# A change to a kernel

A Trainium2 kernel in Tile for eight cores. Each change is traced through the code before it is run; then its result is given, and at the end why.

## The inputs

From the reference program:

~~~python
kernel_name = 'mk_xattn_ffn_d1_seqx_r4_a4951e'
~~~

The reference program's inputs, by name, type and shape, before any split over the cores:

~~~text
x: bfloat16 [32, 112, 512]
ctx_512: bfloat16 [32, 375, 128]
L0_xattn_Wq: bfloat16 [512, 512]
L0_xattn_Wkv_expand: bfloat16 [1024, 128]
L0_xattn_Wout: bfloat16 [512, 512]
L0_ffn_gate_w: bfloat16 [8, 512]
L0_ffn_expert_fc1: bfloat16 [8, 352, 512]
L0_ffn_expert_fc2: bfloat16 [8, 352, 512]
L0_ffn_expert_proj: bfloat16 [8, 512, 352]
L0_ffn_shared_fc1: bfloat16 [1408, 512]
L0_ffn_shared_fc2: bfloat16 [1408, 512]
L0_ffn_shared_proj: bfloat16 [512, 1408]
L0_ffn_shared_gate_w: bfloat16 [1, 512]
~~~

## The kernel

This version passes the check below.

~~~python
import contextlib
import concourse.bass as bass
from concourse import mybir
from concourse.libnrt import PhysicalAddress, get_dma_mask_from_physical, logical_to_physical_core_id
BF = mybir.dt.bfloat16
F32 = mybir.dt.float32
U32 = mybir.dt.uint32
ACT = mybir.ActivationFunctionType
ALU = mybir.AluOpType
AX = mybir.AxisListType
CAP = 160
FULL = 448
NB = 4
S = 112
D8 = ("core_a", "core_b", "hbm")
def input_shard_spec():
    return {
        "x": (D8, None, None),
        "ctx_512": (D8, None, None),
        "L0_ffn_expert_fc1": (D8, None, None),
        "L0_ffn_expert_fc2": (D8, None, None),
        "L0_ffn_expert_proj": (None, D8, None),
        "L0_ffn_shared_fc1": (D8, None),
        "L0_ffn_shared_fc2": (D8, None),
        "L0_ffn_shared_proj": (D8, None),
    }
def kernel(tc, ins, outs):
    nc = tc.nc
    x, ctx = ins["x"], ins["ctx_512"]
    Wq, Wkv, Wout = ins["L0_xattn_Wq"], ins["L0_xattn_Wkv_expand"], ins["L0_xattn_Wout"]
    gw, sgw = ins["L0_ffn_gate_w"], ins["L0_ffn_shared_gate_w"]
    ef1, ef2, ep = ins["L0_ffn_expert_fc1"], ins["L0_ffn_expert_fc2"], ins["L0_ffn_expert_proj"]
    sf1, sf2, sp = ins["L0_ffn_shared_fc1"], ins["L0_ffn_shared_fc2"], ins["L0_ffn_shared_proj"]
    out = outs[0]
    xs_d = nc.dram_tensor("xs_d", [8 * FULL, 512], BF)
    o_d = nc.dram_tensor("o_d", [8 * FULL, 512], BF)
    cnt = [0]
    def evac(o, i):
        cnt[0] += 1
        if cnt[0] % 2:
            nc.scalar.copy(o, i)
        else:
            nc.vector.tensor_copy(o, i)
    with (
        tc.sbuf_pool(name="const", bufs=1) as cp,
        tc.sbuf_pool(name="wts", bufs=1) as wp,
        tc.psum_pool(name="ps", bufs=8) as pp,
        contextlib.ExitStack() as stack,
    ):
        def mmtile(shape, dt=F32):
            return pp.tile(shape, dt, name="mm", tag="mm", bufs=8)
        evA = wp.tile([128, 8, 2, 4, 176], BF, name="evA")
        evB = wp.tile([128, 8, 2, 4, 352], BF, name="evB")
        evC = wp.tile([128, 8, 4, 3, 2, 64], BF, name="evC")
        evD = wp.tile([128, 8, 11, 64], BF, name="evD")
        evL = wp.tile([128, 2, 4, 3, 128], BF, name="evL")
        ident = cp.tile([128, 128], BF, name="ident")
        ones = cp.tile([128, 128], BF, name="ones")
        triu = cp.tile([S, S], BF, name="triu")
        iota8 = cp.tile([S, 8], F32, name="iota8")
        iotaE = cp.tile([S, 8], F32, name="iotaE")
        xsb = cp.tile([S, NB, 512], BF, name="xsb")
        gwT = cp.tile([128, 4, 9], BF, name="gwT")
        oh = cp.tile([S, NB, 2, 8], F32, name="oh")
        msel = cp.tile([S, NB, 8], BF, name="msel")
        top = cp.tile([S, NB, 8], F32, name="top")
        tix = cp.tile([S, NB, 8], U32, name="tix")
        tixf = cp.tile([S, NB, 2], F32, name="tixf")
        lg = cp.tile([S, NB, 9], F32, name="lg")
        pos = cp.tile([S, NB, 8], F32, name="pos")
        jk = cp.tile([S, NB, 2, 8], F32, name="jk")
        slf = cp.tile([S, NB, 2], F32, name="slf")
        exw = cp.tile([S, NB, 8], F32, name="exw")
        es = cp.tile([S, NB, 1], F32, name="es")
        wts = cp.tile([S, NB, 2], F32, name="wts")
        sig = cp.tile([S, NB, 1], F32, name="sig")
        slot = cp.tile([S, NB, 2], U32, name="slot")
        halfc = cp.tile([S, 2], F32, name="halfc")
        nc.vector.memset(halfc[:], -0.5)
        def rstd_of(stat_in, n, pool, tag, bufs=1):
            st = pool.tile([S, n, 6], F32, name="st" + tag, bufs=bufs)
            mv = pool.tile([S, n, 2], F32, name="mv" + tag, bufs=bufs)
            rs = pool.tile([S, n, 1], F32, name="rs" + tag, bufs=bufs)
            for i in range(n):
                nc.vector.bn_stats(st[:, i, :], stat_in[i])
                nc.vector.bn_aggr(mv[:, i, :], st[:, i, :])
            nc.gpsimd.tensor_scalar_add(rs[:], mv[:, :, 1:2], 1e-5)
            nc.gpsimd.tensor_tensor(rs[:, :, 0], rs[:, :, 0], halfc[:, 0:n], ALU.pow)
            return mv, rs
        if True:
            stack2 = stack.enter_context(contextlib.ExitStack())
            ap = stack2.enter_context(tc.sbuf_pool(name="attn", bufs=1))
            ctxT = ap.tile([128, FULL], BF, name="ctxT")
            wkT = ap.tile([128, 1024], BF, name="wkT")
            woT = ap.tile([128, 4, 512], BF, name="woT")
            qT = ap.tile([128, 4, FULL], BF, name="qT")
            kT = ap.tile([128, 4, FULL], BF, name="kT")
            vv = ap.tile([S, NB, 16, 33], BF, name="vv")
            E = ap.tile([128, 16, S], BF, name="E")
            mask4 = ap.tile([S, 1, S], BF, name="mask4")
            Mt = [ap.tile([S, 128], BF, name="Mt%d" % b) for b in range(NB)]
            mp = stack.enter_context(tc.sbuf_pool(name="mid", bufs=1, side="right", reuse_waits="tile"))
            wq2 = mp.tile([128, 2, 4, 512], BF, name="wq2", tag="tx")
            xnT = mp.tile([128, 4, FULL], BF, name="xnT", tag="txn")
            rawB = mp.tile([88, 2, 4, 512], BF, name="rawB", tag="ths", padded_shape=[128, 2, 4, 616])
            wor = mp.tile([128, 4, 512], BF, name="wor", tag="two")
            sp_ = stack2.enter_context(tc.sbuf_pool(name="start", bufs=1))
            stack.enter_context(tc.manual_schedule())
            def raw(shape, name):
                return sp_.tile(shape, BF, name=name)
            wqr, wqT = wq2[:, 0], wq2[:, 1]
            ctxr = raw([S, NB, 128], "ctxr")
            wkr = raw([128, 8, 128], "wkr")
            xns = [sp_.tile([S, 512], BF, name="xn", tag="xn", bufs=4) for b in range(NB)]
            rawA = raw([88, 2, 2, 512], "rawA")
            mnA = raw([128, 2, 4, 176], "mnA")
            gr = sp_.tile([S, 512], BF, name="gr", tag="xn", bufs=4)
            rawC = raw([128, 4, 352], "rawC")
            rawD = raw([128, 4, 128], "rawD")
            rawE = raw([64, 8, 48], "rawE")
            rawF = raw([64, 3, 8, 16], "rawF")
            mnB = raw([128, 2, 4, 352], "mnB")
            mnC = raw([128, 4, 3, 2, 64], "mnC")
            mnD = raw([128, 11, 64], "mnD")
            xv = x[:, :, :].rearrange("b p c -> p b c")
            wqv = Wq[:, :].rearrange("(k p) c -> p k c", p=128)
            nc.sync.dma_start(out=xsb[:, 0:2], in_=xv[:, 0:2])
            nc.scalar.dma_start(out=wkr[:], in_=Wkv[:, :].rearrange("(k p) c -> p k c", p=128))
            nc.sync.dma_start(out=ctxr[:], in_=ctx[:, 0:S, :].rearrange("b p c -> p b c"))
            nc.scalar.dma_start(out=wqr[:, :, 0:256], in_=wqv[:, :, 0:256])
            nc.sync.dma_start(out=xsb[:, 2:4], in_=xv[:, 2:4])
            nc.scalar.dma_start(out=wqr[:, :, 256:512], in_=wqv[:, :, 256:512])
            nc.sync.dma_start(out=rawA[:, 0], in_=sf1[:, :].rearrange("(k p) c -> p k c", p=88))
            nc.sync.dma_start(out=rawA[:, 1], in_=sf2[:, :].rearrange("(k p) c -> p k c", p=88))
            for f, wsrc in enumerate((ef1, ef2)):
                nc.sync.dma_start(out=rawB[:, f], in_=wsrc[0, :, :].rearrange("(k p) c -> p k c", p=88))
            nc.sync.dma_start(out=wor[:], in_=Wout[:, :].rearrange("(k p) c -> p k c", p=128))
            for e2 in range(2):
                nc.sync.dma_start(out=rawC[64 * e2:64 * e2 + 64],
                                  in_=ep[:, :, :].rearrange("(a t) c f -> t c a f", t=2)[e2])
            spv = sp[:, :].rearrange("c (r f) -> c r f", r=8)
            nc.sync.dma_start(out=rawD[0:64], in_=spv[:, 0:4, 0:128])
            nc.sync.dma_start(out=rawD[64:128], in_=spv[:, 4:8, 0:128])
            nc.sync.dma_start(out=rawE[:], in_=spv[:, :, 128:176])
            nc.sync.dma_start(out=gr[0:8, :], in_=gw[:, :])
            nc.sync.dma_start(out=gr[8:9, :], in_=sgw[:, :])
            nc.vector.memset(ones[:], 1.0)
            nc.gpsimd.affine_select(out=ident[:], in_=ones[:], pattern=[[-1, 128]], compare_op=ALU.is_equal,
                                    fill=0.0, base=0, channel_multiplier=1)
            wt = mmtile([128, 512])
            for _ in range(32):
                nc.tensor.matmul(wt[:, 0:128], ones[:], ones[:], start=True, stop=True)
            nc.vector.memset(mnD[:], 0.0)
            nc.vector.memset(mask4[:], 0.0)
            nc.vector.memset(E[:], 0.0)
            nc.vector.memset(vv[:, :, :, 32:33], 1.0)
            nc.gpsimd.affine_select(out=mask4[:], in_=mask4[:], pattern=[[0, 1], [-1, S]], compare_op=ALU.is_ge,
                                    fill=-1e30, base=0, channel_multiplier=1)
            cc_block = contextlib.ExitStack()
            cc = cc_block.enter_context(tc.collective(replica_groups=[list(range(8))],
                                                      shared_outs=[evA[:], evB[:], evC[:], evD[:]], sems=4))
            def send(i, ev, o, m):
                cc.remote_dma_broadcast_einops(o, m, remote_sem=cc.sems[i], repeat="R p f -> S p R f")
                cc.wait_inc(cc.sems[i], 16, acquire=[ev[:]])
            for p in range(2):
                mv, rs = rstd_of([xsb[:, 2 * p, :], xsb[:, 2 * p + 1, :]], 2, sp_, "1_%d" % p)
                for i in range(2):
                    b = 2 * p + i
                    nc.vector.tensor_scalar(xns[b][:], xsb[:, b, :], mv[:, i, 0:1], rs[:, i, :], ALU.subtract, ALU.mult)
            for b in range(NB):
                nc.gpsimd.tensor_copy(Mt[b][:, 0:S], mask4[:, 0, :])
            nc.gpsimd.affine_select(out=E[:], in_=E[:], pattern=[[0, 16], [-1, S]], compare_op=ALU.not_equal,
                                    fill=1.0, base=0, channel_multiplier=1)
            nc.gpsimd.affine_select(out=E[:], in_=E[:], pattern=[[-1, 16], [0, S]], compare_op=ALU.not_equal,
                                    fill=1.0, base=-S, channel_multiplier=1)
            def tr_half(src, dst, h, copy):
                t = mmtile([128, 1024], BF)
                for c2 in range(2):
                    cc_ = h * 2 + c2
                    for k in range(4):
                        o = c2 * 512 + k * 128
                        nc.tensor.transpose(t[:, o:o + 128], src[:, k, cc_ * 128:cc_ * 128 + 128], ident[:])
                copy(dst[:, 2 * h:2 * h + 2, :].rearrange("p a b -> p (a b)"), t[:])
            t = mmtile([128, 1024], BF)
            for k in range(8):
                nc.tensor.transpose(t[:, k * 128:k * 128 + 128], wkr[:, k, :], ident[:])
            nc.scalar.copy(wkT[:], t[:])
            t = mmtile([128, 1024], BF)
            for b in range(NB):
                nc.tensor.transpose(t[:, b * S:b * S + S], ctxr[:, b, :], ident[0:S, 0:S])
            nc.scalar.copy(ctxT[:], t[:, 0:448])
            tr_half(wqr, wqT, 0, nc.scalar.copy)
            tr_half(wqr, wqT, 1, nc.scalar.copy)
            for g in range(4):
                t = mmtile([128, 512])
                nc.tensor.matmul(t[:, 0:448], wkT[:, g * 128:g * 128 + 128], ctxT[:], start=True, stop=True)
                nc.vector.tensor_copy(kT[:, g, :], t[:, 0:448])
            def xn_t(b):
                t = mmtile([128, 1024], BF)
                for c in range(4):
                    nc.tensor.transpose(t[:, c * S:c * S + S], xns[b][:, c * 128:c * 128 + 128], ident[0:S, 0:S])
                nc.scalar.copy(xnT[:, :, b * S:(b + 1) * S], t[:, 0:448].rearrange("p (a q) -> p a q", a=4))
            xn_t(0)
            xn_t(1)
            for f in range(2):
                t = mmtile([128, 1024], BF)
                for c in range(4):
                    for k in range(2):
                        o = c * 176 + k * 88
                        nc.tensor.transpose(t[:, o:o + 88], rawA[:, f, k, c * 128:c * 128 + 128], ident[0:88, 0:88])
                (nc.vector.tensor_copy if f else nc.scalar.copy)(mnA[:, f].rearrange("p a b -> p (a b)"), t[:, 0:704])
            send(0, evA, evA[:].rearrange("p r a b c -> p r (a b c)"), mnA[:].rearrange("p a b c -> p (a b c)"))
            xn_t(2)
            xn_t(3)
            for g in range(4):
                t = mmtile([128, 512])
                for c in range(4):
                    nc.tensor.matmul(t[:, 0:448], wqT[:, c, g * 128:g * 128 + 128], xnT[:, c, :], start=c == 0, stop=c == 3)
                nc.scalar.mul(qT[:, g, :], t[:, 0:448], 1.0 / (32.0 ** 0.5))
            def fill_v(b):
                t = mmtile([S, 512])
                nc.tensor.matmul(t[:], ctxT[:, b * S:b * S + S], wkT[:, 512:1024], start=True, stop=True)
                nc.scalar.copy(vv[:, b, :, 0:32], t[:].rearrange("p (h d) -> p h d", h=16))
            nc.gpsimd.affine_select(out=triu[:], in_=ones[0:S, 0:S], pattern=[[1, S]], compare_op=ALU.is_gt,
                                    fill=0.0, base=0, channel_multiplier=-1)
            nc.gpsimd.iota(iota8[:], [[1, 8]], base=0, channel_multiplier=0, allow_small_or_imprecise_dtypes=True)
            nc.gpsimd.iota(iotaE[:], [[FULL, 8]], base=0, channel_multiplier=0, allow_small_or_imprecise_dtypes=True)
            nc.gpsimd.tensor_copy(rawF[:].rearrange("p l r i -> p r l i"), rawE[:].rearrange("p r (l i) -> p r l i", l=3))
            for k in range(2):
                nc.sync.dma_start(
                    out=xs_d[:, :].rearrange("(e r) c -> e r c", e=8)[:, 80 * k:80 * k + 80, :].rearrange("e p c -> p e c"),
                    in_=mnD[0:80].rearrange("p a b -> p (a b)")[:, 0:512].rearrange("p (o c) -> p o c", o=1).to_broadcast([80, 8, 512]))
            def fill_b(f, h):
                def go():
                    t = mmtile([128, 1024], BF)
                    for c2 in range(2):
                        c = h * 2 + c2
                        for k in range(4):
                            o = c2 * 352 + k * 88
                            nc.tensor.transpose(t[:, o:o + 88], rawB[:, f, k, c * 128:c * 128 + 128], ident[0:88, 0:88])
                    nc.scalar.copy(mnB[:, f, 2 * h:2 * h + 2, :].rearrange("p a b -> p (a b)"), t[:, 0:704])
                    if f == 1 and h == 1:
                        send(1, evB, evB[:].rearrange("p r a b c -> p r (a b c)"), mnB[:].rearrange("p a b c -> p (a b c)"))
                return go
            def fill_c(h):
                def go():
                    t = mmtile([128, 1024], BF)
                    for a2_ in range(2):
                        a = h * 2 + a2_
                        for ch in range(3):
                            o = a2_ * 384 + ch * 128
                            b0 = (0, 128, 224)[ch]
                            nc.tensor.transpose(t[:, o:o + 128], rawC[:, a, b0:b0 + 128], ident[:])
                    nc.vector.tensor_copy(mnC[:, 2 * h:2 * h + 2].rearrange("p a b c d -> p (a b c d)"), t[:, 0:768])
                    nc.vector.memset(mnC[0:32, 2 * h:2 * h + 2, 2, :, :], 0.0)
                    if h == 1:
                        send(2, evC, evC[:].rearrange("p r a b c d -> p r (a b c d)"), mnC[:].rearrange("p a b c d -> p (a b c d)"))
                return go
            def fill_d():
                t = mmtile([128, 1024], BF)
                for j in range(4):
                    nc.tensor.transpose(t[:, j * 128:j * 128 + 128], rawD[:, j, :], ident[:])
                for l in range(3):
                    nc.tensor.transpose(t[:, 512 + l * 64:576 + l * 64], rawF[:, l].rearrange("p r i -> p (r i)"), ident[0:64, 0:64])
                tv = t[:, 0:512].rearrange("p (j h c) -> p j h c", j=4, h=2)
                nc.scalar.copy(mnD[:, 0:4, :], tv[:, :, 0, :])
                nc.scalar.copy(mnD[:, 4:8, :], tv[:, :, 1, :])
                nc.scalar.copy(mnD[:, 8:11, :], t[:, 512:704].rearrange("p (l c) -> p l c", l=3))
                send(3, evD, evD[:].rearrange("p r a b -> p r (a b)"), mnD[:].rearrange("p a b -> p (a b)"))
            def fill_g():
                t = mmtile([128, 1024], BF)
                for c in range(4):
                    nc.tensor.transpose(t[:, c * 16:c * 16 + 9], gr[0:9, c * 128:c * 128 + 128], ident[0:9, 0:9])
                nc.scalar.copy(gwT[:], t[:, 0:64].rearrange("p (c n) -> p c n", c=4)[:, :, 0:9])
            fills = [fill_b(0, 0), fill_b(0, 1), fill_b(1, 0), fill_b(1, 1),
                     lambda: tr_half(wor, woT, 0, nc.scalar.copy), lambda: tr_half(wor, woT, 1, nc.vector.tensor_copy),
                     fill_c(0), fill_c(1), fill_d, fill_g]
            def fill():
                if fills:
                    fills.pop(0)()
            a2 = stack2.enter_context(tc.sbuf_pool(name="att2", bufs=2))
            MTs, PTs, AOs, AOTs, nrm = {}, {}, {}, {}, {}
            def toks(b):
                return slice(b * S, (b + 1) * S)
            def st_a(b):
                for t2 in range(2):
                    sps = [mmtile([S, 512]) for jj in range(2)]
                    for jj in range(2):
                        nc.tensor.matmul(sps[jj][:, 0:448], ident[0:S, 0:S], mask4[:].to_broadcast([S, 4, S]),
                                         start=True, stop=False, skip_group_check=True)
                    for g in range(4):
                        for jj in range(2):
                            r = slice(32 * (2 * t2 + jj), 32 * (2 * t2 + jj) + 32)
                            nc.tensor.matmul(sps[jj][:, g * S:g * S + S], qT[r, g, toks(b)], kT[r, g, toks(b)],
                                             start=False, stop=g == 3, skip_group_check=True)
                    for jj in range(2):
                        c0 = S + 8 * t2 + 4 * jj
                        nc.vector.tensor_reduce(
                            out=Mt[b][:, c0:c0 + 4],
                            in_=sps[jj][:, 0:448].rearrange("p (g k) -> p g k", g=4),
                            axis=AX.X, op=ALU.max, negate=True)
            def st_bt(b):
                t = mmtile([128, 1024], BF)
                nc.tensor.transpose(t[:, 0:S], Mt[b][:], ident[0:S, 0:S])
                MTs[b] = a2.tile([128, S], BF, name="MT", bufs=3)
                nc.scalar.copy(MTs[b][:], t[:, 0:S])
            def st_be(b):
                PT = PTs[b] = a2.tile([S, 16, S], BF, name="PT", bufs=3)
                for t2 in range(2):
                    sps = [mmtile([S, 512]) for jj in range(2)]
                    for jj in range(2):
                        for g in range(4):
                            h = (2 * t2 + jj) * 4 + g
                            nc.tensor.matmul(sps[jj][:, g * S:g * S + S], E[:, h, :], MTs[b][:],
                                             start=g == 0, stop=False, skip_group_check=True)
                    for g in range(4):
                        for jj in range(2):
                            r = slice(32 * (2 * t2 + jj), 32 * (2 * t2 + jj) + 32)
                            nc.tensor.matmul(sps[jj][:, g * S:g * S + S], kT[r, g, toks(b)], qT[r, g, toks(b)],
                                             start=False, stop=g == 3, skip_group_check=True)
                    for jj in range(2):
                        j = 2 * t2 + jj
                        nc.scalar.activation(PT[:, 4 * j:4 * j + 4, :].rearrange("p g q -> p (g q)"),
                                             sps[jj][:, 0:448], ACT.Exp)
            def st_c(b):
                AO = AOs[b] = a2.tile([S, 16, 32], BF, name="AO", bufs=3)
                for hf in range(2):
                    t = mmtile([S, 512])
                    tv = t[:, 0:264].rearrange("p (h d) -> p h d", h=8)
                    for h8 in range(8):
                        h = hf * 8 + h8
                        hp = (h % 4) * 4 + h // 4
                        nc.tensor.matmul(tv[:, h8, :], PTs[b][:, hp, :], vv[:, b, h, :], start=True, stop=True,
                                         skip_group_check=True)
                    rc = a2.tile([S, 8, 1], F32, name="rc")
                    nc.vector.reciprocal(rc[:], tv[:, :, 32:33])
                    nc.vector.tensor_tensor(AO[:, hf * 8:hf * 8 + 8, :], tv[:, :, 0:32], rc[:].to_broadcast([S, 8, 32]), ALU.mult)
            def st_dt(b):
                t = mmtile([128, 1024], BF)
                for g in range(4):
                    nc.tensor.transpose(t[:, g * S:g * S + S], AOs[b][:, 4 * g:4 * g + 4, :], ident[0:S, 0:S])
                AOTs[b] = a2.tile([128, 4, S], BF, name="AOT")
                nc.scalar.copy(AOTs[b][:], t[:, 0:448].rearrange("p (a q) -> p a q", a=4))
            def st_dw(b):
                t = mmtile([S, 512])
                for g in range(4):
                    nc.tensor.matmul(t[:], AOTs[b][:, g, :], woT[:, g, :], start=g == 0, stop=g == 3)
                nc.vector.tensor_tensor(x2[:, b, :], t[:], xsb[:, b, :], ALU.add)
                mv, rs = rstd_of([x2[:, b, :]], 1, a2, "2_%d" % b, 1)
                nrm[b] = (mv, rs)
            def st_dn(b):
                mv, rs = nrm[b]
                nc.vector.tensor_scalar(xn2s[b], x2[:, b, :], mv[:, 0, 0:1], rs[:, 0, :], ALU.subtract, ALU.mult)
            def st_et(b):
                t = mmtile([128, 1024], BF)
                for c in range(4):
                    nc.tensor.transpose(t[:, c * S:c * S + S], xn2s[b][:, c * 128:c * 128 + 128], ident[0:S, 0:S])
                nc.scalar.copy(xn2T[:, :, toks(b)], t[:, 0:448].rearrange("p (a q) -> p a q", a=4))
            def st_er(b):
                t = mmtile([S, 512])
                for c in range(4):
                    nc.tensor.matmul(t[:, 0:9], xn2T[:, c, toks(b)], gwT[:, c, :], start=c == 0, stop=c == 3)
                nc.vector.tensor_copy(lg[:, b, :], t[:, 0:9])
                nc.vector.max(top[:, b, :], lg[:, b, 0:8])
                nc.vector.max_index(tix[:, b, :], top[:, b, :], lg[:, b, 0:8])
            scat = []
            def route_a(p):
                bs = slice(2 * p, 2 * p + 2)
                nc.vector.tensor_copy(tixf[:, bs, :], tix[:, bs, 0:2])
                for k in range(2):
                    nc.vector.tensor_tensor(oh[:, bs, k, :], tixf[:, bs, k:k + 1].to_broadcast([S, 2, 8]),
                                            iota8[:].rearrange("p (o e) -> p o e", o=1).to_broadcast([S, 2, 8]), ALU.is_equal)
                nc.vector.tensor_tensor(msel[:, bs, :], oh[:, bs, 0, :], oh[:, bs, 1, :], ALU.add)
            def route_b(p):
                bs = slice(2 * p, 2 * p + 2)
                t = mmtile([S, 512])
                for i in range(2):
                    b = 2 * p + i
                    for bb in range(b + 1):
                        nc.tensor.matmul(t[:, 8 * i:8 * i + 8], triu[:] if bb == b else ones[0:S, 0:S], msel[:, bb, :],
                                         start=bb == 0, stop=bb == b, skip_group_check=True)
                nc.vector.tensor_tensor(pos[:, bs, :], t[:, 0:16].rearrange("p (b e) -> p b e", b=2),
                                        iotaE[:].rearrange("p (o e) -> p o e", o=1).to_broadcast([S, 2, 8]), ALU.add)
                for k in range(2):
                    nc.vector.tensor_tensor(jk[:, bs, k, :], oh[:, bs, k, :], pos[:, bs, :], ALU.mult)
                nc.vector.tensor_reduce(out=slf[:, bs, :], in_=jk[:, bs], axis=AX.X, op=ALU.add)
                nc.vector.tensor_copy(slot[:, bs, :], slf[:, bs, :])
                for b in (2 * p, 2 * p + 1):
                    for k in range(2):
                        ins_ = nc.gpsimd.indirect_dma_start(out=xs_d[:, :], out_offset=bass.IndirectOffsetOnAxis(ap=slot[:, b, k:k + 1], axis=0),
                                                            in_=xn2s[b], in_offset=None)
                        ins_ = getattr(ins_, "ins", ins_)
                        for o_ in scat:
                            tc.declare_no_dep(ins_, o_, reason="the scatters write distinct rows")
                        scat.append(ins_)
            def left_fc():
                for f in range(2):
                    for c in range(4):
                        nc.gpsimd.tensor_copy(evL[:, f, c].rearrange("p l (r i) -> p r l i", r=8),
                                              evA[:, :, f, c, 128:176].rearrange("p r (l i) -> p r l i", l=3))
            def shared_fc(pool, j, th):
                n = th.stop - th.start
                ts = [mmtile([128, 512]) for f in range(2)]
                for f in range(2):
                    for c in range(4):
                        nc.tensor.matmul(ts[f][:, 0:n], evA[:, j, f, c, 0:128] if j < 8 else evL[:, f, c, j - 8, :], xn2T[:, c, th],
                                         start=c == 0, stop=c == 3)
                sl = pool.tile([128, 224], BF, name="sl", bufs=2)
                nc.scalar.activation(sl[:, 0:n], ts[0][:, 0:n], ACT.Silu)
                nc.vector.tensor_tensor(hs[:, j, th], ts[1][:, 0:n], sl[:, 0:n], ALU.mult)
            ALLT, H0, H1 = slice(0, 448), slice(0, 224), slice(224, 448)
            def S0(n=1):
                for _ in range(n):
                    shared_fc(a2, *sh.pop(0))
            sh = [(j, H0) for j in range(11)] + [(j, H1) for j in range(11)]
            st_a(0); fill(); fill_v(0); st_a(1); fill(); st_bt(0); fill_v(1); fill(); st_a(2); st_be(0); fill_v(2); st_bt(1); fill(); st_a(3); st_be(1)
            st_c(0); fill(); fill_v(3); st_bt(2); st_dt(0); fill(); fill()
            x2 = mp.tile([S, NB, 512], F32, name="x2", tag="tx")
            xn2T = mp.tile([128, 4, FULL], BF, name="xn2T", tag="txn")
            hs = mp.tile([128, 11, FULL], BF, name="hs", tag="ths")
            xn2a = mp.tile([128, 4, 512], BF, name="xn2a", tag="two")
            xn2s = [xn2a[0:S, b, :] for b in range(NB)]
            st_be(2); st_dw(0); left_fc(); fill(); st_bt(3); st_c(1); st_dt(1); fill(); st_dn(0); st_be(3); st_dw(1); st_et(0); fill(); st_c(2); st_dt(2); st_dn(1); st_dw(2); st_et(1); st_er(0); st_c(3); st_dt(3)
            st_dn(2); st_dw(3); st_er(1)
            route_a(0)
            while fills:
                fill()
            cc_block.close()
            S0(); st_dn(3); S0(); route_b(0); st_et(2); S0(); st_er(2); st_et(3); S0(); st_er(3); route_a(1); S0(2); route_b(1)
            S0(12)
            stack2.close()
            fp = stack.enter_context(tc.sbuf_pool(name="ffn", bufs=2, reuse_waits="tile"))
            xs_v = xs_d[:, :].rearrange("(e r) c -> e r c", e=8)
            o_v = o_d[:, :].rearrange("(e r) c -> e r c", e=8)
            xg = [fp.tile([128, 4, 512], BF, name="xg%d" % i, bufs=1) for i in range(2)]
            xl = [fp.tile([128, 512], BF, name="xl%d" % i, bufs=1) for i in range(2)]
            for i in range(2):
                nc.sync.dma_start(out=xg[i][:], in_=xs_v[4 * i:4 * i + 4, 0:128, :].rearrange("e p c -> p e c"))
                for e in range(4):
                    (nc.sync if e % 2 else nc.scalar).dma_start(out=xl[i][32 * e:32 * e + 32, :], in_=xs_v[4 * i + e, 128:CAP, :])
            xlTs, xes, hes = {}, {}, {}
            def ex_l(i):
                xlTs[i] = fp.tile([128, 4, 128], BF, name="xlT")
                t = mmtile([128, 1024], BF)
                for c in range(4):
                    nc.tensor.transpose(t[:, c * 128:c * 128 + 128], xl[i][:, c * 128:c * 128 + 128], ident[:])
                nc.vector.tensor_copy(xlTs[i][:].rearrange("p a b -> p (a b)"), t[:, 0:512])
            def ex_x(e):
                t = mmtile([128, 1024], BF)
                for c in range(4):
                    nc.tensor.transpose(t[:, c * 128:c * 128 + 128], xg[e // 4][:, e % 4, c * 128:c * 128 + 128], ident[:])
                xe = xes[e] = fp.tile([128, 4, CAP], BF, name="xe", bufs=3)
                nc.vector.tensor_copy(xe[:, :, 0:128], t[:, 0:512].rearrange("p (a b) -> p a b", a=4))
                nc.gpsimd.tensor_copy(xe[:, :, 128:CAP], xlTs[e // 4][:, :, 32 * (e % 4):32 * (e % 4) + 32])
            def ex_f(e):
                ts = [mmtile([128, 512]) for f in range(2)]
                for f in range(2):
                    for ch in range(3):
                        b0 = (0, 128, 224)[ch]
                        for c in range(4):
                            nc.tensor.matmul(ts[f][:, ch * CAP:ch * CAP + CAP], evB[:, e, f, c, b0:b0 + 128], xes[e][:, c, :],
                                             start=c == 0, stop=c == 3, skip_group_check=True)
                sl = fp.tile([128, 3 * CAP], BF, name="sle")
                he = hes[e] = fp.tile([128, 3, CAP], BF, name="he", bufs=8)
                nc.scalar.activation(sl[:], ts[0][:, 0:3 * CAP], ACT.Silu)
                nc.vector.tensor_tensor(he[:].rearrange("p a b -> p (a b)"), ts[1][:, 0:3 * CAP], sl[:], ALU.mult)
            def ex_g(e):
                t = mmtile([128, 512])
                for ch in range(3):
                    nc.tensor.matmul(t[:], hes[e][:, ch, 0:128], evC[:, :, e // 2, ch, e % 2, :], start=ch == 0, stop=ch == 2)
                og = fp.tile([128, 512], BF, name="og", bufs=6)
                nc.scalar.copy(og[:], t[:])
                nc.sync.dma_start(out=o_d[e * FULL:e * FULL + 128, :], in_=og[:])
            def ex_gl(i):
                t = mmtile([128, 512])
                for ch in range(3):
                    for e4 in range(4):
                        e = 4 * i + e4
                        nc.tensor.matmul(t[32 * e4:32 * e4 + 32, :], hes[e][:, ch, 128:CAP], evC[:, :, e // 2, ch, e % 2, :],
                                         start=ch == 0, stop=ch == 2, skip_group_check=True)
                og = fp.tile([128, 512], BF, name="ogl")
                nc.vector.tensor_copy(og[:], t[:])
                for e4 in range(4):
                    (nc.sync if e4 % 2 else nc.scalar).dma_start(out=o_v[4 * i + e4, 128:CAP, :], in_=og[32 * e4:32 * e4 + 32, :])
            ex_l(0); ex_x(0); ex_x(1); ex_f(0); ex_x(2); ex_f(1); ex_g(0); ex_x(3); ex_f(2); ex_g(1)
            ex_l(1); ex_x(4); ex_f(3); ex_g(2); ex_x(5); ex_f(4); ex_g(3); ex_gl(0)
            ex_x(6); ex_f(5); ex_g(4); ex_x(7); ex_f(6); ex_g(5); ex_f(7); ex_g(6); ex_g(7); ex_gl(1)
            nc.vector.tensor_tensor(exw[:], top[:], top[:, :, 0:1].to_broadcast([S, NB, 8]), ALU.subtract)
            nc.scalar.activation(sig[:], lg[:, :, 8:9], ACT.Tanh, scale=0.5)
            nc.vector.tensor_scalar(sig[:], sig[:], 0.5, 0.5, ALU.mult, ALU.add)
            for j, th in sh:
                shared_fc(fp, j, th)
            nc.scalar.activation(exw[:], exw[:], ACT.Exp)
            nc.vector.tensor_reduce(out=es[:], in_=exw[:], axis=AX.X, op=ALU.add)
            nc.vector.reciprocal(es[:], es[:])
            nc.vector.tensor_tensor(wts[:], exw[:, :, 0:2], es[:].to_broadcast([S, NB, 2]), ALU.mult)
            evBf = evB[:].rearrange("p r a b c -> p (r a b c)")
            evO = [evBf[0:S, b * 4096:(b + 1) * 4096].rearrange("p (r c) -> p r c", r=8) for b in range(NB)]
            yo = fp.tile([S, NB, 512], BF, name="yo", bufs=1)
            ov = out[:, :, :].rearrange("(r b) p c -> b p r c", b=NB)
            with tc.collective(replica_groups=[list(range(8))], shared_outs=[evB[:]], sems=NB) as cc:
                gts = [[fp.tile([S, 512], BF, name="gt%d" % k, bufs=4) for k in range(2)] for b in range(NB)]
                for b in range(NB):
                    for k in range(2):
                        nc.gpsimd.indirect_dma_start(out=gts[b][k][:], out_offset=None, in_=o_d[:, :],
                                                     in_offset=bass.IndirectOffsetOnAxis(ap=slot[:, b, k:k + 1], axis=0))
                for b in range(NB):
                    t = mmtile([S, 512])
                    for j in range(11):
                        nc.tensor.matmul(t[:], hs[:, j, toks(b)], evD[:, :, j, :], start=j == 0, stop=j == 10)
                    nc.vector.scalar_tensor_tensor(x2[:, b, :], gts[b][0][:], wts[:, b, 0:1], x2[:, b, :], ALU.mult, ALU.add)
                    nc.vector.scalar_tensor_tensor(x2[:, b, :], gts[b][1][:], wts[:, b, 1:2], x2[:, b, :], ALU.mult, ALU.add)
                    nc.vector.scalar_tensor_tensor(yo[:, b, :], t[:], sig[:, b, :], x2[:, b, :], ALU.mult, ALU.add)
                for arm in tc.SwitchCoreId([mybir.EngineType.Pool, mybir.EngineType.SP], n=128):
                    rank = arm.logical % 8
                    phys = [logical_to_physical_core_id(arm.logical - rank + r, 0) for r in range(8)]
                    masks = [get_dma_mask_from_physical(phys[r], phys[0]) for r in range(8)]
                    if rank == 0:
                        cc.wait_entry_barrier(synchronizes=[evB[:]])
                        for b in range(NB):
                            nc.sync.dma_start(out=ov[b][:, 0, :], in_=yo[:, b, :])
                            cc.wait_inc(cc.sems[b], sum(m.bit_count() for m in masks[1:]), acquire=[evO[b]])
                            nc.sync.dma_start(out=ov[b][:, 1:8, :], in_=evO[b][:, 1:8, :])
                    else:
                        pa = PhysicalAddress.from_phys(phys[0], node_id=arm.node_id_4)
                        for b in range(NB):
                            cc.remote_dma(evO[b][:, rank, :], yo[:, b, :], remote_sem=cc.sems[b], pid=pa.pnc,
                                          routing_id=pa.rid, dma_engine_mask=masks[rank])
~~~

## The check

Each version is built for the chip and then run in the instruction-level simulator with its race detector on. The run must end, and the outputs must be finite and agree with the reference within bounds. A version can fail by a data race, a semaphore race, a deadlock, NaN or inf, wrong values, a read of memory that it has not written, or a refusal by the build. The simulator fills memory that was never written with NaN and refuses most reads of bytes that still belong to an earlier tile. Tile gives a tile its slot at its first write; tiles of one tag take their slots in the order in which the code first writes them, while other ready work may be reordered; a deadlock over slots is found when the kernel is built.

## Change 1, to the kernel above

~~~diff
--- before.py
+++ after.py
@@ -413,20 +413,18 @@
                 for _ in range(n):
                     shared_fc(a2, *sh.pop(0))
             sh = [(j, H0) for j in range(11)] + [(j, H1) for j in range(11)]
-            st_a(0); fill(); fill_v(0); st_a(1); fill(); st_bt(0); fill_v(1); fill(); st_a(2); st_be(0); fill_v(2); st_bt(1); fill(); st_a(3); st_be(1)
-            st_c(0); fill(); fill_v(3); st_bt(2); st_dt(0); fill(); fill()
+            st_a(0); fill(); fill_v(0); st_a(1); fill(); st_bt(0); fill(); fill_v(1); st_a(2); st_be(0); st_bt(1); fill_v(2); fill(); left_fc(); st_a(3); st_be(1)
+            st_c(0); st_bt(2); fill(); fill_v(3); st_be(2); st_dt(0); st_c(1); fill(); st_bt(3)
             x2 = mp.tile([S, NB, 512], F32, name="x2", tag="tx")
             xn2T = mp.tile([128, 4, FULL], BF, name="xn2T", tag="txn")
             hs = mp.tile([128, 11, FULL], BF, name="hs", tag="ths")
             xn2a = mp.tile([128, 4, 512], BF, name="xn2a", tag="two")
             xn2s = [xn2a[0:S, b, :] for b in range(NB)]
-            st_be(2); st_dw(0); left_fc(); fill(); st_bt(3); st_c(1); st_dt(1); fill(); st_dn(0); st_be(3); st_dw(1); st_et(0); fill(); st_c(2); st_dt(2); st_dn(1); st_dw(2); st_et(1); st_er(0); st_c(3); st_dt(3)
-            st_dn(2); st_dw(3); st_er(1)
-            route_a(0)
+            st_dw(0); st_dt(1); st_be(3); st_dn(0); st_dw(1); st_c(2); fill(); fill(); st_et(0); st_dt(2); st_dn(1); st_c(3); st_er(0); st_et(1); st_dw(2)
             while fills:
                 fill()
             cc_block.close()
-            S0(); st_dn(3); S0(); route_b(0); st_et(2); S0(); st_er(2); st_et(3); S0(); st_er(3); route_a(1); S0(2); route_b(1)
+            st_dt(3); st_dn(2); S0(); st_er(1); route_a(0); st_dw(3); S0(); route_b(0); st_dn(3); S0(); st_et(2); S0(); st_er(2); st_et(3); S0(); st_er(3); route_a(1); S0(2); route_b(1)
             S0(12)
             stack2.close()
             fp = stack.enter_context(tc.sbuf_pool(name="ffn", bufs=2, reuse_waits="tile"))
~~~

### Trace

1. The hunk, line by line.
 - First st_ line: moves `fill()` ahead of `fill_v(1)`, swaps `fill_v(2)` with `st_bt(1)`, and adds `left_fc()` before `st_a(3)` (Pool; reads evA, writes evL).
 - Second line: moves `st_be(2)`, `st_c(1)` and `st_bt(3)` ahead of the x2, xn2T, hs and xn2a tiles (tags tx, txn, ths, two). The trailing `fill(); fill()` pair becomes a single later `fill()`.
 - Third line: a new order of dw, dt, be, dn, c, et and er with two `fill()` calls. It replaces the old line that had three.
 - The old `st_dn(2); st_dw(3); st_er(1)` and `route_a(0)` move behind `cc_block.close()`, together with `st_dt(3)`.

2. Fill order. The list is 1 to 4 `fill_b`, 5 and 6 `tr_half(wor, ...)`, 7 and 8 `fill_c`, 9 `fill_d`, 10 `fill_g`. In the new first line, calls come after st_a(0), after st_a(1), after st_bt(0) and after fill_v(2), which makes four. The second line calls after st_bt(2) and after st_c(1), making six. The third line calls twice after st_c(2), making eight. The `while fills` loop then runs 9 and 10.

3. Are the retired "mid" tiles finished when their successors are written? Six fills precede the new tiles, so rawB's last reader (call 4) and wor's last reader (call 6) are already issued. x2 takes wq2's place, and wqT was last read in the qT matmuls. hs needs 11*448*2 = 9856 bytes, and the padded rawB holds 2*4*616*2 = 9856. All four successions hold. woT is complete before `st_dw(0)`.

4. Do the rotating att2 slots still turn over?
 - MT has 3 slots. MT3 in st_bt(3) needs MT0 released, and its last reader st_be(0) is earlier.
 - PT has 3 slots. st_be(3) needs PT0, whose reader st_c(0) is earlier.
 - AO has 3 slots. st_c(3) needs AO0, which st_dt(0) read earlier.
 - AOT has 2 slots. st_dt(2) needs AOT0 (st_dw(0) done), and st_dt(3) needs AOT1 (st_dw(1) done).
 No cycle appears.

5. Does each attention stage have its inputs? st_be(2) follows st_bt(2), which follows st_a(2). st_c(1) follows st_be(1) and fill_v(1). st_bt(3) follows st_a(3). st_c(2) follows st_be(2) and fill_v(2). st_c(3) follows st_be(3) and fill_v(3). These are ordered.

6. Does the earlier `left_fc()` read evA before it arrives? It stands after `send(0, evA, ...)`, whose `cc.wait_inc(cc.sems[0], 16, acquire=[ev[:]])` acquires evA. It is still inside the collective block, as it was before. evL has no earlier owner, and its readers (shared_fc with j >= 8) run after the close. Nothing wrong is visible in the printed lines.

7. Does the router have its weights? `st_er(b)` issues `nc.tensor.matmul(t[:, 0:9], xn2T[:, c, toks(b)], gwT[:, c, :], ...)`. The only writer of gwT is `fill_g`: `nc.scalar.copy(gwT[:], ...)`. No memset touches gwT, and `gr` is only the raw DMA target.
 - Before the change: seven fills before x2 and three in the third line make ten, and the tenth stands between st_et(0) and st_c(2), ahead of `st_er(0)`.
 - After the change: `st_er(0)` stands after eight fills, with `fill_d` and `fill_g` still in the list. They run only in the `while fills` loop after `st_dw(2)`.
 So the code traces the matmul's read of gwT when no write of it exists.

8. Could reordering rescue this? Dependencies follow the traced order, so the later ScalarE copy becomes a write after the read, not its producer. The section also runs under `tc.manual_schedule()`. The four matmuls of st_er(0) therefore take gwT bytes with no writer at all; gwT is a bufs=1 const tile with no earlier data.

9. The remaining places. st_er(1) to st_er(3) follow the while loop and read a filled gwT. route_a(0) follows st_er(0) and st_er(1). st_dw(3) follows st_dt(3), and st_dn(3) follows st_dw(3). route_b(0) follows route_a(0), and route_b(1) follows route_a(1). st_dn(2) follows st_dw(2), and st_et(2) follows st_dn(2). These hold.

10. Weighing. Slot rotation, tile succession and the moved left_fc close. The one fault is certain on every schedule: `st_er(0)` reads gwT before `fill_g` writes it. NaN in lg for batch 0 would only be a consequence of that same read. The forecast is a read of memory that was never written, met at the first matmul of st_er(0), or already when the builder sees a read of a tile that has no write.

Verdict before the run: it reads memory that it has not written, or goes out of bounds (chance of passing: 3 in 100).

### Result

The version read memory that it had not written, or went out of bounds.

~~~text
concourse.bass_interp.WorkerFailure: Worker process crashed during simulation: 1 (exit code 1), 2 (exit code 1), 3 (exit code 1), 4 (exit code 1), 8 (exit code 1)
Worker 1 raised RuntimeError: Attempt to read data for sbuf tensor gwT_114 (id: 17) accessed memory that's uninitialized
(The other workers' errors are in this exception's `raised`, and on stderr.)
~~~

## Trying a fix

Step 7 found it: the message's gwT_114 (id: 17) is gwT, read uninitialized by st_er(0) after eight fills, before tenth-place fill_g. Workers 1, 2, 3, 4 and 8 crashed; only Worker 1's text is printed. Moving st_er(0) beside st_er(1), behind the drain, preserves the fill order.

~~~diff
--- before.py
+++ after.py
@@ -421,9 +421,9 @@
             xn2a = mp.tile([128, 4, 512], BF, name="xn2a", tag="two")
             xn2s = [xn2a[0:S, b, :] for b in range(NB)]
-            st_dw(0); st_dt(1); st_be(3); st_dn(0); st_dw(1); st_c(2); fill(); fill(); st_et(0); st_dt(2); st_dn(1); st_c(3); st_er(0); st_et(1); st_dw(2)
+            st_dw(0); st_dt(1); st_be(3); st_dn(0); st_dw(1); st_c(2); fill(); fill(); st_et(0); st_dt(2); st_dn(1); st_c(3); st_et(1); st_dw(2)
             while fills:
                 fill()
             cc_block.close()
-            st_dt(3); st_dn(2); S0(); st_er(1); route_a(0); st_dw(3); S0(); route_b(0); st_dn(3); S0(); st_et(2); S0(); st_er(2); st_et(3); S0(); st_er(3); route_a(1); S0(2); route_b(1)
+            st_dt(3); st_dn(2); S0(); st_er(0); st_er(1); route_a(0); st_dw(3); S0(); route_b(0); st_dn(3); S0(); st_et(2); S0(); st_er(2); st_et(3); S0(); st_er(3); route_a(1); S0(2); route_b(1)
             S0(12)
             stack2.close()
~~~

The while loop now runs fill_g before any router stage, so every gwT read has its producer, and both router stages still precede route_a(0). The moved stage takes one rotating PSUM tile and releases it with its own copy. The S0 calls consume 19 of the 22 shared pairs, and both H1 transposes precede the twelfth. A fault hidden in the reordered collective section remains possible but looks unlikely. Chance of passing: 91 in 100.

The patched version passed the check.

The pass confirms that the check accepts `st_er(0)` behind the drain; nothing was run on a chip. The patch cures the fault, since the write of `gwT` is now traced before every read. It gives up the early place of `st_er(0)`, ahead of `cc_block.close()` and the first `S0()`, which the change had kept. Two more `fill()` calls ahead of the old place would also serve by the count (not run).

## Why change 1 failed

The deciding rule, that a read needs an earlier write, is stated in the check. Before the change only the count of `fill()` calls protected `st_er(0)`: the tenth stood ahead of it, and no other line ties `st_er(0)` to `fill_g`.

A chip would be harmed too: the router of batch 0 would use whatever bytes lie in `gwT`, because the code orders no write before that read (not run).

The trace in hindsight. The forecast was right, by the true cause. Step 7 decided it and holds. Step 2's count of four, six and eight calls recounts correctly, as does the old ten in step 7.

Step 10 left open whether the builder or the matmul would object; the message shows that the simulator raised the error. Step 6 left `left_fc()` partly open with "Nothing wrong is visible"; the patched version keeps that placement and passes the simulator, which settles it for the check only. The slot and succession checks of steps 3 and 4 stand likewise, since the patch moves only `st_er(0)`, which writes no tile of those tags. No second fault showed.

To carry over. When stages are reordered around a queue of deferred work drained by `fill()` calls, recount the calls before each reader and match them to the entry that writes the tile it reads, here `fill_g` before `st_er(0)`.
